# A change to a kernel

A Trainium2 kernel in raw Bass for eight cores. Each change is traced through the code before it is run; then its result is given, and at the end why.

## The inputs

The reference program's inputs, by name, type and shape, before any split over the cores:

~~~text
L0_attn_x: float32 [8, 2048, 1024]
L0_attn_W_kv: float32 [1024, 256]
L0_attn_g_kv: float32 [256]
L0_attn_W_kdec: float32 [256, 1024]
L0_attn_W_vdec: float32 [256, 1024]
L0_attn_W_q: float32 [1024, 512]
L0_attn_W_qdec: float32 [512, 1024]
L0_attn_W_krope: float32 [1024, 512]
L0_attn_W_qrope: float32 [512, 512]
L0_attn_W_o: float32 [1024, 1024]
L0_ffn_wqkv: float32 [2, 1024, 1536]
L0_ffn_q_scale: float32 [2, 64]
L0_ffn_k_scale: float32 [2, 64]
L0_ffn_wo: float32 [2, 512, 1024]
L0_ffn_ln_g: float32 [2, 1024]
L0_ffn_ln_b: float32 [2, 1024]
L0_ffn_w1: float32 [2, 1024, 5460]
L0_ffn_b1: float32 [2, 5460]
L0_ffn_w2: float32 [2, 2730, 1024]
L0_ffn_b2: float32 [2, 1024]
~~~

## The kernel

This version passes the check below. Parts that the changes do not touch are left out, as marked.

~~~python
import itertools
import numpy as np
import ml_dtypes
import concourse.bass as bass
import concourse.mybir as mybir
from concourse.bass_utils import run_bass_kernel_spmd
F32 = mybir.dt.float32
BF16 = mybir.dt.bfloat16
AF = mybir.ActivationFunctionType
ALU = mybir.AluOpType
AX = mybir.AxisListType
T = 2048
D = 1024
NCH = 8
MLA_SCALE = 1.0 / float(np.sqrt(96.0))
HID = 2730
NHC = 22
GA_ROW = 64
WINDOW = 512
QK_SCALE = 8.0
NEG = -1.0e30
SLACK = 60.0
def _host_constants():
# ... lines 24 to 46 left out
    c["c_rope"] = np.stack([np.tile(np.cos(fr), (8, 1)),
                            np.concatenate([np.tile(-np.sin(fr), (4, 1)), np.tile(np.sin(fr), (4, 1))])]
# ... lines 49 to 63 left out
def vap(h, col_off, dims):
    a = h if isinstance(h, bass.AP) else h.ap()
    return bass.AP(a.tensor, a.offset + col_off, [list(a.ap[0])] + [list(d) for d in dims])
def build_program():
    nc = bass.Bass("TRN2", target_bir_lowering=False)
    sems = {}
    def S(name):
        if name not in sems:
            sems[name] = nc.alloc_semaphore(name=name)
        return sems[name]
    xT_in = nc.dram_tensor("xT", [D, T], F32, kind="ExternalInput").ap()
    out_t = nc.dram_tensor("out", [D, T], F32, kind="ExternalOutput").ap()
# ... lines 76 to 83 left out
    W = {k: nc.dram_tensor(k, v, F32, kind="ExternalInput").ap() for k, v in wshapes.items()}
    C = {}
    for k, arr in _host_constants().items():
        dt = BF16 if arr.dtype == ml_dtypes.bfloat16 else F32
        C[k] = nc.dram_tensor(k, list(arr.shape), dt, kind="ExternalInput").ap()
    kc_hbm = nc.dram_tensor("kc_scratch", [8, 128, T], BF16, kind="Internal").ap()
    qx_hbm = nc.dram_tensor("qx_scratch", [8, 128, T], BF16, kind="Internal").ap()
    kr_hbm = nc.dram_tensor("kr_scratch", [4, 128, T], BF16, kind="Internal").ap()
    qr_hbm = nc.dram_tensor("qr_scratch", [4, 128, T], BF16, kind="Internal").ap()
    v_hbm = nc.dram_tensor("v_scratch", [16, 128, 1024], BF16, kind="Internal").ap()
    at_hbm = nc.dram_tensor("at_scratch", [D, T], BF16, kind="Internal").ap()
    P1 = nc.alloc_psum_tensor("P1", [128, 2048], F32)
    P2 = nc.alloc_psum_tensor("P2", [128, 1024], F32)
    P3 = nc.alloc_psum_tensor("P3", [128, 1024], F32)
    def bank(q):
        if q < 4:
            return P1[:, q * 512:(q + 1) * 512]
        if q < 6:
            return P2[:, (q - 4) * 512:(q - 3) * 512]
        return P3[:, (q - 6) * 512:(q - 5) * 512]
    def region(off, size, names):
        out, end = [], off + size
        for nm, shape, dt in names:
            out.append(nc.alloc_sbuf_tensor_at(nm, list(shape), dt, offset=off))
            off += int(np.prod(shape[1:])) * mybir.dt.size(dt)
        assert off <= end, (names[0][0], off, end)
        return out
    CO_AT = (nc.sbuf_base + 63) & ~63
    id_bf, mask2, bones, sel, onesf, pcol, bnd, tri = region(CO_AT, 2688, [
        ("id_bf", [128, 128], BF16), ("mask2", [128, 256], BF16), ("bones", [128, 64], BF16),
        ("sel", [128, 128], BF16), ("onesf", [128, 128], F32), ("pcol", [128, 152], F32),
        ("bnd", [128, 24], F32), ("tri", [128, 128], BF16)])
    Y_AT = CO_AT + 2688
    XB_AT = Y_AT + 65600
# ... lines 118 to 120 left out
    QW_AT = R3_AT + 16384
    WO_AT = QW_AT + 24576
# ... lines 123 to 161 left out
    (QW,) = region(QW_AT, 24576, [("QW", [128, 8 * 1536], BF16)])
    (WO,) = region(WO_AT, 8192, [("WO", [128, 4 * 1024], BF16)])
# ... lines 164 to 183 left out
    def xbsh(c, lo, n):
        o = c * (T + 1) + lo + (0 if c >= 4 else 1)
        return XB[:, o:o + n]
    def xbc(c, lo, n):
        o = c * (T + 1) + lo + 1
        return XB[:, o:o + n]
    fplan = []
    fwait = []
    def fput(ev):
        fplan.append(ev)
        for it in fwait:
            it[0] -= 1
        while fwait and min(fwait)[0] <= 0:
            it = min(fwait)
            fwait.remove(it)
            fplan.append(it[2])
    def flater(units, ev):
        fwait.append([units, len(fplan) + 0.01 * len(fwait), ev])
    def f_stats(b):
        fplan.append(("lsum0", b))
        fplan.append(("lst0", b))
    def f_first(b, norm):
        for i, ev in enumerate((("kv", b, 0), ("kv", b, 1), ("qc", b, 0), ("qc", b, 1), ("qc", b, 2),
                                ("kvs", b), ("qc", b, 3))):
            fput(ev)
            if norm is not None and i in (2, 6):
                fplan.append(("lap0", norm, i // 4))
        for m in range(4):
            fput(("kr", b, m))
            flater(2, ("rad", "kr", b, m))
            if norm is not None and m % 2:
                fplan.append(("lap0", norm, 2 + m // 2))
        flater(3, ("nb", 0, b))
    def f_second(b, norm):
        for m in range(4):
            fput(("qr", b, m))
            flater(2, ("rad", "qr", b, m))
            if norm is not None:
                fplan.append(("lap0", norm, m))
        flater(3, ("nb", 1, b))
# ... lines 224 to 237 left out
    def f_content(ty, ms):
        for m in ms:
            for b in range(4):
                fput((("kc", "qx")[ty], m, b))
            flater(6, ("nb", 2 + ty, m))
    def f_v(g):
        for tt in range(16):
            fput(("v", g, tt))
# ... lines 246 to 253 left out
    while fwait:
        it = min(fwait)
        fwait.remove(it)
        fplan.append(it[2])
# ... lines 258 to 262 left out
    for ev in fplan:
# ... lines 264 to 272 left out
        elif k in ("kr", "qr"):
            r = rope_no[ev] = len(rope_no)
            done = [("rt_v", r + 1)]
        elif k in ("kc", "qx"):
# ... lines 277 to 287 left out
    FU = len(sems_of)
    nb_use = [fuse[ev] for ev in fplan if ev[0] == "nb"]
    def nb_pieces(ev):
        ty, i = ev[1], ev[2]
        if ty < 2:
            return [(("kr", "qr")[ty], i, m) for m in range(4)]
        return [(("kc", "qx")[ty - 2], i, b) for b in range(4)]
    group_of = {}
    for ev in fplan:
        if ev[0] == "nb":
            for j, pc_ in enumerate(nb_pieces(ev)):
                group_of[pc_] = (nb_no[ev], j)
    def nb_col(ev):
        ty, i = ev[1], ev[2]
        return (0, 4, 8, 16)[ty] + i
    ph_heads = {(0, 0): (0, 1, 2, 3, 4), (0, 1): (5, 6), (1, 0): (7, 8, 9, 10), (1, 1): (11, 12, 13, 14, 15)}
    ph_slots = {(0, 0): 80, (0, 1): 44, (1, 0): 80, (1, 1): 80}
    mitems = []
    for ph in ((0, 0), (0, 1), (1, 0), (1, 1)):
        for h in ph_heads[ph]:
            for qb in range(4):
                for kp in range(2 * qb + 2):
                    mitems.append((h, qb, kp))
    m_last = {}
    for i, (h, qb, kp) in enumerate(mitems):
        m_last[4 * h + qb] = i
    def m_tiles(i):
        h, qb, kp = mitems[i]
        out = []
        for q in range(2):
            kt = 2 * kp + q
            q0 = max(0, 128 * (kt - 4 * qb))
            out.append((kt, q0, 512 - q0, 512 if q else q0, kt >= 4 * qb))
        return out
# ... lines 322 to 326 left out
    NIT = len(items)
# ... lines 328 to 330 left out
    def item_parts(n):
        w, p, j = items[n]
        if w == 0:
            return ([(0, 0, 512, 0)], [(1, 128, 384, 128), (3, 384, 128, 0)], [(2, 256, 256, 256)])[j]
        if j == 0:
            return [(4 * w - 1, 0, 512, 0)]
        if j == 1:
            return [(4 * w, 0, 512, 0)]
        q = j - 2
        return [(4 * w - 4 + q, 0, 128 * (q + 1), 0),
                (4 * w + q + 1, 128 * (q + 1), 384 - 128 * q, 128 * (q + 1))]
    def item_mask(n):
        w, p, j = items[n]
        if w == 0:
            return ((0, 128, 1), (0, 128, 2), (256, 128, 1))[j]
        if j == 0:
            return (384, 0, 1)
        if j == 1:
            return (0, 128, 1)
        return (128 * (j - 2), 0, 2)
    def item_cols(n):
        return (256, 512) if items[n][0] == 0 and items[n][2] == 2 else (0, 512)
# ... lines 353 to 355 left out
    def put(ev, dt):
        clock[0] += dt
        plan.append(ev)
        drop()
    def drop():
        while late and min(late)[0] <= clock[0]:
            it = min(late)
            late.remove(it)
            clock[0] += it[3]
            plan.append(it[2])
    def later(after, ev, dt):
        late.append((clock[0] + after, len(plan) + 0.001 * len(late), ev, dt))
    def qk_units(b, t):
        for c in range(4):
            put(("qk", b, t, c), 1.75)
            if c == 3:
                later(3.5, ("nrm", b, t), 0.3)
                base = 7.0 if t == 0 else 13.0
                later(base, ("rope", b, t), 0.0)
                for cc in range(4):
                    later(base + 7.0 + 0.9 * cc, ("bc", b, t, cc), 0.25)
            yield None
    def v_units(b):
        for i in range(4):
            put(("v", b, i), 1.75)
            if b == 3 and i == 3:
                ln_units(0, 0.5)
            yield None
# ... lines 384 to 386 left out
    def ln_units(b, after):
        for nm, i, dt in ln_steps:
            later(after + dt, (nm, b) if i is None else (nm, b, i), 2.2 if nm == "lst" else 0.0)
    def wo_units(b):
        for m in range(8):
            put(("wo", b, m), 0.9)
            yield None
        if b == 1:
            ready = [it[0] for it in late if it[2] == ("lax", 0, 3)]
            ln_units(1, max([1.0] + [r - clock[0] + 0.1 for r in ready]))
# ... lines 397 to 402 left out
    def flush(w):
        for it in sorted(late):
            if it[2][0] in ("nrm", "rope", "bc") and it[2][1] <= w:
                late.remove(it)
                plan.append(it[2])
# ... lines 408 to 450 left out
    def ln_list(b):
        return [(nm, b) if i is None else (nm, b, i) for nm, i, dt in ln_steps]
    ln2, ln3 = ln_list(2), ln_list(3)
    s2_ln = {0: ln2[0:3], 1: ln2[3:5], 2: ln2[5:7], 4: ln2[7:8], 5: ln2[8:10], 6: ln2[10:12], 7: ln2[12:14],
             8: ln2[14:16], 9: ln3[0:3], 10: ln3[3:5], 11: ln3[5:7], 13: ln3[7:8], 14: ln3[8:10],
             15: ln3[10:12], 16: ln3[12:14], 17: ln3[14:16], 18: [("mld", None)]}
    w2_parts = (0, 4, 8, 13, 17, 22)
    mi = 0
    s2_plan = {}
    for ly in range(2):
        out = s2_plan[ly] = []
        lo_head = ph_heads[(ly, 0)][0]
        hi_head = ph_heads[(ly, 1)][-1]
        for hh in range(2):
            for hc in range(NHC):
                for blk in range(2):
                    if hh == 0:
                        for ev in s2_ln.get(2 * hc + blk, ()):
                            if ev[0] == "mld":
                                out += [("mld", lo_head), ("mld", lo_head + 1)]
                            else:
                                out.append(ev)
                    out.append(("w1", hh, hc, blk))
                if hc + 4 < NHC:
                    out.append(("d_w1", hh, hc + 4))
                if hc == 16:
                    out.append(("d_w2", hh, 0))
                if hc == 18:
                    out.append(("d_w2", hh, 1))
            hs = ph_heads[(ly, hh)]
            n1 = mi + sum(20 for h in hs)
            first, slots_n = mi, ph_slots[(ly, hh)]
            sc_done, av_done = mi, mi
            def m_av(i):
                out.append(("mav", i))
                h, qb, kp = mitems[i]
                if m_last[4 * h + qb] == i:
                    out.append(("mnm", 4 * h + qb))
                    if qb == 3 and h + 2 <= hi_head:
                        out.append(("mld", h + 2))
                    if qb == 3 and h in (11, 13):
                        out.append(("att", h // 2, None))
                    if h == 15:
                        out.append(("att", 7, qb))
            if (ly, hh) == (1, 1):
                out.append(("d_wom",))
            for slot in range(80):
                j, q = divmod(slot, 5)
                if (ly, hh) == (1, 1) and slot == 5:
                    out += [("att", c, None) for c in range(5)]
                m, blk = divmod(j, 2)
                if q == 0 and blk == 0:
                    if hh == 0 and m >= 4:
                        out.append(("d_w1", 1, m - 4))
                    if m >= 1 and m + 1 < 8:
                        out.append(("d_w2", hh, m + 1))
                out.append(("w2p", hh, m, blk, q) if q < 4 else ("w2", hh, m, blk))
                want = min(n1, first + (n1 - first) * (slot + 1) // slots_n)
                while sc_done < want:
                    out.append(("msc", sc_done))
                    if sc_done > first:
                        out.append(("mmk", sc_done - 1))
                    sc_done += 1
                    if sc_done == n1:
                        out.append(("mmk", n1 - 1))
                    if sc_done - av_done > 2:
                        m_av(av_done)
                        av_done += 1
                if sc_done == n1 and av_done < n1:
                    while av_done < n1:
                        m_av(av_done)
                        av_done += 1
                    if (ly, hh) == (0, 1):
                        out.append(("d_next",))
            mi = n1
    base_plan = plan
    plans = [base_plan + s2_plan[0], base_plan + s2_plan[1]]
    use = {}
    use_done = []
    for ev in plans[0]:
        if ev[0] in ("qk", "nrm", "bc", "v", "wo"):
            use[ev] = len(use_done)
            use_done.append(ev)
# ... lines 534 to 537 left out
    FB = len(use_done)
# ... lines 539 to 558 left out
    NST = 120
    def w1_step(hh, hc, blk):
        return 60 * hh + 2 * hc + blk
    def w2_step(hh, m, blk):
        return 60 * hh + 44 + 2 * m + blk
    mk_no = {}
    for i, (h, qb, kp) in enumerate(mitems):
        if kp >= 2 * qb:
            mk_no[i] = len(mk_no)
    ph_items, ph_blocks = {}, {}
    cnt_i = cnt_b = 0
    for ph in ((0, 0), (0, 1), (1, 0), (1, 1)):
        cnt_i += 20 * len(ph_heads[ph])
        cnt_b += 4 * len(ph_heads[ph])
        ph_items[ph], ph_blocks[ph] = cnt_i, cnt_b
    def after_front(e):
        e.wait_ge(S("fr_pe"), FU)
        e.wait_ge(S("nb_v"), 24)
        e.wait_ge(S("ce_a"), 32)
        e.wait_ge(S("ce_v"), 32)
        e.wait_ge(S("va_a"), 32)
        e.wait_ge(S("va_v"), 32)
# ... lines 581 to 586 left out
    def tensor_program(e):
        for ev in fplan:
# ... lines 589 to 685 left out
            elif kind == "nb":
# ... lines 687 to 699 left out
                mm.then_inc(S("fr_pe"), 1)
        e.wait_ge(S("bf_v"), 4)
        for i in range(4):
            e.transpose(P1[0:1, i * 128:(i + 1) * 128], nbm[:, 28 + i:29 + i],
                        id_f32[:, :]).then_inc(S("bf_pe"), 1)
        for u in range(FU - 4, FU):
            for nm, cnt in sems_of[u]:
                e.wait_ge(S(nm), cnt)
        e.wait_ge(S("bf_v"), 5)
        for l in range(2):
            e.wait_ge(S("qkvw"), 32 * (l + 1))
            for ev in plans[l]:
                kind = ev[0]
                if ev in use or kind == "lst":
                    u = use[ev] if ev in use else use[ev + (0,)]
                    if bank_free[u] is not None:
                        nm, per, cnt = bank_free[u]
                        e.wait_ge(S(nm), per * l + cnt)
                    elif l:
                        e.wait_ge(S("s2_v"), NST * l)
                    pf = P3[:, (u % 2) * 512:(u % 2) * 512 + 512]
                if kind == "qk":
                    b, t, c = ev[1:]
                    if t == 0 and c == 0:
                        if l == 0:
                            e.wait_ge(S("xc_a"), 16)
                            e.wait_ge(S("g0"), 16)
                        else:
                            e.wait_ge(S("xw_a"), (15, 16, 31, 32)[b])
                    for k in range(8):
                        o = k * 1536 + 512 * (1 - t) + c * 128
                        mm = e.matmul(pf, QW[:, o:o + 128], xbsh(k, b * 512, 512),
                                      start=(k == 0), stop=(k == 7))
                    mm.then_inc(S("fb_pe"), 1)
                elif kind == "v":
                    b, i = ev[1:]
                    for k in range(8):
                        mm = e.matmul(pf, xbsh(k, (4 * b + i) * 128, 128),
                                      QW[:, k * 1536 + 1024:k * 1536 + 1536],
                                      start=(k == 0), stop=(k == 7))
                    mm.then_inc(S("fb_pe"), 1)
                elif kind == "nrm":
                    b, t = ev[1:]
                    e.wait_ge(S("sq_g"), 32 * l + 8 * b + 4 * t + 4)
                    for c in range(4):
                        o = c * T + b * 512
                        mm = e.matmul(pf[32 * c:32 * c + 32, :], bones[:, 0:32],
                                      qkf[t][:, o:o + 512], start=True, stop=True)
                    mm.then_inc(S("fb_pe"), 1)
                elif kind == "bc":
# ... lines 750 to 752 left out
                    e.matmul(pf, sel[32 * c:32 * c + 32, :], rs[t][32 * c:32 * c + 32, :],
                             start=True, stop=True).then_inc(S("fb_pe"), 1)
                elif kind == "wo":
                    b, m = ev[1:]
                    e.wait_ge(S("wo"), 16 * (l + 1))
                    e.wait_ge(S("on_v"), 32 * l + 8 * (b + 1))
                    for p in range(4):
# ... lines 760 to 763 left out
                elif kind == "sc":
# ... lines 765 to 770 left out
                    elif l:
                        e.wait_ge(S("mx_a"), ph_items[0, 1])
                        e.wait_ge(S("mo_v"), ph_blocks[0, 1])
                    o = (n % 2) * 1024
                    parts = item_parts(n)
# ... lines 776 to 811 left out
                elif kind == "lst":
                    b = ev[1]
                    e.wait_ge(S("ls_g"), 4 * l + b + 1)
                    e.matmul(pf, onesf[:, :], acc_s[:, :], start=True, stop=True).then_inc(S("fb_pe"), 1)
                    u1 = use[("lst", b, 1)]
                    nm, per, cnt = bank_free[u1]
                    e.wait_ge(S(nm), per * l + cnt)
                    e.wait_ge(S("lq_v"), 4 * (4 * l + b + 1))
                    e.matmul(P3[:, (u1 % 2) * 512:(u1 % 2) * 512 + 512], onesf[:, :], acc_q[:, 0:512],
                             start=True, stop=True).then_inc(S("fb_pe"), 1)
                elif kind == "w1":
                    hh, hc, blk = ev[1:]
                    i = 2 * hc + blk
                    if i >= 3:
                        e.wait_ge(S("s2_v"), NST * l + w1_step(hh, 0, 0) + i - 2)
                    elif hh == 0:
                        e.wait_ge(S("ex_a"), NIT * (l + 1))
                        e.wait_ge(S("on_v"), 32 * (l + 1))
                    else:
                        e.wait_ge(S("mx_a"), ph_items[l, 0])
                        e.wait_ge(S("mo_v"), ph_blocks[l, 0])
                    ch = NHC * (2 * l + hh) + hc
                    e.wait_ge(S(f"w1s{ch % 4}"), 16 * (ch // 4 + 1))
                    tb = 2 * hh + blk
                    if hc == 0:
                        e.wait_ge(S("la_a"), 32 * l + 8 * (tb + 1))
                    nm_ = 128 if hc < NHC - 1 else HID - 128 * (NHC - 1)
                    wb = W1R[ch % 4]
                    for q in range(2 if hc < NHC - 1 else 1):
                        mw = 128 if hc < NHC - 1 else GA_ROW + nm_
                        for k in range(8):
                            mm = e.matmul(bank(2 * (i % 3) + q)[0:mw, :],
                                          wb[:, k * 256 + q * 128:k * 256 + q * 128 + mw],
                                          xbc(k, tb * 512, 512), start=(k == 0), stop=(k == 7))
                    mm.then_inc(S("w1_pe"), 1)
                elif kind in ("w2p", "w2"):
                    hh, m, blk = ev[1:4]
                    j = 2 * m + blk
                    q = ev[4] if kind == "w2p" else 4
                    ch = 8 * (2 * l + hh) + m
                    if q == 0:
                        if j == 0:
                            e.wait_ge(S("s2_v"), NST * l + w1_step(hh, NHC - 1, 1) + 1)
                        if j >= 2:
                            e.wait_ge(S("s2_v"), NST * l + w2_step(hh, 0, 0) + j - 1)
                        elif hh == 0:
                            e.wait_ge(S("lm_v"), 8 * (l + 1))
                        e.wait_ge(S(f"w2s{ch % 2}"), 16 * (ch // 2 + 1))
                    for k in range(w2_parts[q], w2_parts[q + 1]):
                        kp = 128 if k < NHC - 1 else HID - 128 * (NHC - 1)
                        mm = e.matmul(bank(6 + j % 2), W2R[ch % 2][0:kp, k * 128:k * 128 + 128],
                                      mid[0:kp, k * 1024 + blk * 512:k * 1024 + blk * 512 + 512],
                                      start=(k == 0), stop=(k == NHC - 1))
                    if q == 4:
                        mm.then_inc(S("w2_pe"), 1)
                    if l == 0 and hh == 0 and j == 0 and q == 0:
                        e.wait_ge(S("bf_v"), 10)
                        e.matmul(bank(4)[:, 0:1], onesf[0:1, :], bnd[0:1, 18:19], start=True,
                                 stop=True).then_inc(S("bb_pe"), 1)
                        e.wait_ge(S("bb_v"), 1)
                elif kind == "msc":
                    i = ev[1]
                    h, qb, kp = mitems[i]
                    if qb == 0 and kp == 0:
                        e.wait_ge(S(f"hd{h % 2}"), 112 * (h // 2 + 1))
                    if i >= 2:
                        e.wait_ge(S("mx_a"), i - 1)
                    o = (i % 2) * 1024
                    for kt, q0, nq, col, diag in m_tiles(i):
                        mm = e.matmul(P1[:, o + col:o + col + nq], kh[h % 2][:, kt * 128:kt * 128 + 128],
                                      qh[h % 2][:, qb * 512 + q0:qb * 512 + 512],
                                      start=True, stop=True)
                    mm.then_inc(S("msc_pe"), 1)
                elif kind == "mav":
                    i = ev[1]
# ... lines 887 to 917 left out
    def vector_program(e):
# ... lines 919 to 921 left out
        e.wait_ge(S("bd_v"), 1)
        e.tensor_tensor(out=qkn[:, :], in0=qkb[:, :], in1=qkn[:, :], op=ALU.max).then_inc(S("bd_v"), 1)
        e.wait_ge(S("bd_v"), 2)
        e.reduce_max(out=bnd[:, 0:4], in_=vap(qkn, 0, [(64, 4), (1, 64)]), axis=AX.X).then_inc(S("bd_v"), 1)
        e.wait_ge(S("bd_v"), 3)
        e.tensor_tensor(out=bnd[:, 4:6], in0=bnd[:, 0:2], in1=bnd[:, 2:4], op=ALU.mult).then_inc(S("bd_v"), 1)
        e.wait_ge(S("bd_v"), 4)
        e.tensor_scalar(out=bnd[:, 4:6], in0=bnd[:, 4:6], scalar1=-8.1, scalar2=SLACK,
                        op0=ALU.mult, op1=ALU.add).then_inc(S("bd_v"), 1)
        e.wait_ge(S("bd_v"), 5)
        e.tensor_scalar(out=bnd[:, 4:6], in0=bnd[:, 4:6], scalar1=0.0, scalar2=None,
                        op0=ALU.min).then_inc(S("bd_v"), 1)
        for ev in fplan:
            kind = ev[0]
# ... lines 936 to 992 left out
            elif kind in ("kc", "qx"):
# ... lines 994 to 996 left out
                if i % 2:
# ... lines 998 to 1005 left out
                    e.wait_ge(S("ce_v"), i // 2 + 1)
                    e.wait_ge(S("fr_pe"), nb_use[max(G - 2, 7)] + 1)
                    e.tensor_tensor(out=sqs[G % 2][:, j * 512:(j + 1) * 512], in0=dst, in1=dst,
                                    op=ALU.mult).then_inc(S("cq_v"), 1)
# ... lines 1010 to 1021 left out
            elif kind == "nb":
                cc = nb_col(ev)
                e.wait_ge(S("fr_pe"), u + 1)
                e.reduce_max(out=nbm[:, cc:cc + 1], in_=pf, axis=AX.X).then_inc(S("nb_v"), 1)
        e.wait_ge(S("nb_v"), 24)
        for i, (lo, n) in enumerate(((0, 4), (4, 4), (8, 8), (16, 8))):
            e.reduce_max(out=nbm[:, 28 + i:29 + i], in_=nbm[:, lo:lo + n], axis=AX.X).then_inc(S("bf_v"), 1)
        e.wait_ge(S("bf_pe"), 4)
        e.reduce_max(out=bnd[0:1, 8:12], in_=vap(P1[0:1, 0:512], 0, [(128, 4), (1, 128)]),
                     axis=AX.X).then_inc(S("bf_v"), 1)
        e.wait_ge(S("bf_v"), 5)
        e.tensor_tensor(out=bnd[0:1, 12:14], in0=bnd[0:1, 8:10], in1=bnd[0:1, 10:12],
                        op=ALU.add).then_inc(S("bf_v"), 1)
        e.wait_ge(S("bf_v"), 6)
        e.tensor_tensor(out=bnd[0:1, 14:15], in0=bnd[0:1, 12:13], in1=bnd[0:1, 13:14],
                        op=ALU.mult).then_inc(S("bf_v"), 1)
        e.wait_ge(S("bf_v"), 7)
        e.tensor_scalar(out=bnd[0:1, 14:15], in0=bnd[0:1, 14:15], scalar1=1.02, scalar2=None,
                        op0=ALU.mult).then_inc(S("bf_v"), 1)
        e.wait_ge(S("bf_a"), 2)
        e.tensor_scalar(out=bnd[0:1, 17:18], in0=bnd[0:1, 16:17], scalar1=-MLA_SCALE, scalar2=SLACK,
                        op0=ALU.mult, op1=ALU.add).then_inc(S("bf_v"), 1)
        e.wait_ge(S("bf_v"), 9)
        e.tensor_scalar(out=bnd[0:1, 18:19], in0=bnd[0:1, 17:18], scalar1=0.0, scalar2=None,
                        op0=ALU.min).then_inc(S("bf_v"), 1)
        after_front(e)
        for l in range(2):
            pc = l * 72
            for ev in plans[l]:
# ... lines 1051 to 1063 left out
                elif kind == "nrm":
                    b, t = ev[1:]
                    i = 8 * l + 2 * b + t
                    e.tensor_scalar(out=pf, in0=pf, scalar1=1e-24, scalar2=None,
                                    op0=ALU.max).then_inc(S("nm_v"), 1)
                elif kind == "rope":
                    b, t = ev[1:]
# ... lines 1071 to 1125 left out
                elif kind == "lst":
# ... lines 1127 to 1130 left out
                    e.tensor_scalar(out=mu[:, :], in0=P3[:, (u0 % 2) * 512:(u0 % 2) * 512 + 512],
                                    scalar1=1.0 / D, scalar2=None, op0=ALU.mult).then_inc(S("lm_v"), 1)
                    e.wait_ge(S("lm_v"), 2 * i + 1)
                    if i:
                        e.wait_ge(S("lz_g"), 4 * i)
# ... lines 1136 to 1139 left out
                    e.scalar_tensor_tensor(out=rstd[:, :], in0=P3[:, (u1 % 2) * 512:(u1 % 2) * 512 + 512],
                                           scalar=1.0 / D, in1=rstd[:, :], op0=ALU.mult,
                                           op1=ALU.subtract).then_inc(S("lm_v"), 1)
                elif kind == "lap":
                    b, q = ev[1:]
# ... lines 1145 to 1148 left out
                    e.tensor_tensor(out=sqr[:, (q % 2) * 1024:(q % 2) * 1024 + 1024],
                                    in0=vap(y, o, [(T + 1, 2), (1, 512)]),
                                    in1=vap(mu, 0, [(0, 2), (1, 512)]),
                                    op=ALU.subtract).then_inc(S("ld_v"), 1)
                elif kind == "w1":
                    hh, hc, blk = ev[1:]
                    i = 2 * hc + blk
                    nm_ = 128 if hc < NHC - 1 else HID - 128 * (NHC - 1)
                    e.wait_ge(S("gl_a"), 88 * l + 44 * hh + i + 1)
                    e.scalar_tensor_tensor(
                        out=mid[0:nm_, hc * 1024 + blk * 512:hc * 1024 + blk * 512 + 512],
                        in0=bank(2 * (i % 3))[0:nm_, :], scalar=pcol[0:nm_, pc + 24 + hc:pc + 25 + hc],
                        in1=glu[i % 2][0:nm_, :], op0=ALU.add, op1=ALU.mult).then_inc(S("s2_v"), 1)
                elif kind == "w2":
                    hh, m, blk = ev[1:]
                    j = 2 * m + blk
                    o = m * (T + 1) + 1 + hh * 1024 + blk * 512
                    e.wait_ge(S("w2_pe"), 32 * l + 16 * hh + j + 1)
                    e.scalar_tensor_tensor(
                        out=y[:, o:o + 512], in0=bank(6 + j % 2), scalar=pcol[:, pc + 16 + m:pc + 17 + m],
                        in1=y[:, o:o + 512], op0=ALU.add, op1=ALU.add).then_inc(S("s2_v"), 1)
                elif kind == "w2p" and (l, ev) == (0, ("w2p", 0, 0, 0, 0)):
                    e.wait_ge(S("bb_pe"), 1)
                    e.tensor_copy(out=bnd[:, 20:21], in_=bank(4)[:, 0:1]).then_inc(S("bb_v"), 1)
                elif kind == "mmk" and ev[1] in mk_no:
                    i = ev[1]
                    lo = m_tiles(i)[0][3]
                    e.wait_ge(S("mx_a"), i + 1)
                    pt = vap(pm[i % 3], lo, [(512 - lo, 2), (1, 128)])
                    e.tensor_tensor(out=pt, in0=pt, in1=vap(tri, 0, [(0, 2), (1, 128)]),
                                    op=ALU.mult).then_inc(S("mk_v"), 1)
                elif kind == "mnm":
                    n = ev[1]
# ... lines 1182 to 1193 left out
    def scalar_program(e):
        e.dma_start(out=onesf[:, :], in_=C["c_onesf"]).then_inc(S("c_on"), 16)
        e.dma_start(out=pcol[:, 0:149], in_=W["par"]).then_inc(S("c_par"), 16)
        e.dma_start(out=qkb[:, :], in_=W["qkb"]).then_inc(S("qkb"), 16)
# ... lines 1198 to 1200 left out
        for ev in fplan:
# ... lines 1202 to 1272 left out
            elif kind == "v":
                g, tt = ev[1:]
                i = v_no[ev]
                if i % 2 == 0:
# ... lines 1277 to 1281 left out
                    e.copy(out=vap(vst, tt * 64, [(1024, 4), (1, 64)]),
                           in_=pf[:, 0:256]).then_inc(S("va_a"), 1)
        e.wait_ge(S("bf_v"), 8)
        e.activation(out=bnd[0:1, 15:16], in_=bnd[0:1, 14:15], func=AF.Ln, bias=pcol[0:1, 148:149],
                     scale=1.0).then_inc(S("bf_a"), 1)
# ... lines 1287 to 1290 left out
        for l in range(2):
            pc = l * 72
            for ev in plans[l]:
# ... lines 1294 to 1314 left out
                elif kind == "sc":
# ... lines 1316 to 1320 left out
                    e.activation(out=vap(PB[n % 3], c0, [(512, 2), (1, c1 - c0)]),
                                 in_=vap(P1, (n % 2) * 1024 + c0, [(512, 2), (1, c1 - c0)]),
                                 func=AF.Exp, bias=bnd[:, 4 + l:5 + l], scale=1.0).then_inc(S("ex_a"), 1)
                elif kind == "nm":
                    pw = ev[1]
# ... lines 1326 to 1350 left out
                elif kind == "lst":
                    b = ev[1]
                    i = 4 * l + b
                    e.wait_ge(S("lm_v"), 2 * i + 2)
                    e.activation(out=rstd[:, :], in_=rstd[:, :], func=AF.Ln, bias=pcol[:, 146:147],
                                 scale=1.0).then_inc(S("ll_a"), 1)
# ... lines 1357 to 1369 left out
                elif kind == "w1":
# ... lines 1371 to 1374 left out
                    if i >= 2:
                        e.wait_ge(S("s2_v"), NST * l + w1_step(hh, 0, 0) + i - 1)
                    if hc < NHC - 1:
                        gate, g0 = bank(2 * (i % 3) + 1), 0
# ... lines 1379 to 1383 left out
                elif kind == "w2" and l == 0:
                    hh, m, blk = ev[1:]
                    o = m * (T + 1) + 1 + hh * 1024 + blk * 512
                    e.wait_ge(S("s2_v"), w2_step(hh, m, blk) + 1)
                    e.copy(out=XB[:, o:o + 512], in_=y[:, o:o + 512]).then_inc(S("xw_a"), 1)
                elif kind == "msc":
# ... lines 1390 to 1395 left out
                    if i == 0:
                        e.wait_ge(S("bb_v"), 1)
                    e.activation(out=pm[i % 3][:, lo:hi],
                                 in_=P1[:, (i % 2) * 1024 + lo:(i % 2) * 1024 + hi], func=AF.Exp,
                                 bias=bnd[:, 20:21], scale=MLA_SCALE).then_inc(S("mx_a"), 1)
                elif kind == "mnm":
                    n = ev[1]
# ... lines 1403 to 1408 left out
                    e.activation(out=dm[:, :], in_=dm[:, :], func=AF.Exp, bias=0.0,
                                 scale=-1.0).then_inc(S("md_a"), 1)
        e.wait_ge(S("s2_v"), 2 * NST)
        for i in range(32):
            blk, m = divmod(i, 8)
# ... lines 1414 to 1416 left out
    def gpsimd_program(e):
# ... lines 1418 to 1431 left out
        for ev in fplan:
            kind = ev[0]
            if kind in ("kr", "qr"):
# ... lines 1435 to 1444 left out
                    e.wait_ge(S("rq_v"), r - 3)
                e.tensor_tensor(out=fst[r % 4][:, :], in0=t1b[r % 3][:, :], in1=rotb[r % 3][:, :],
                                op=ALU.add).then_inc(S("ra_g"), 1)
                if ev == ("qr", 2, 0):
                    e.wait_ge(S("n0s_pe"), 16)
                    e.dma_start(out=wqdec[:, :], in_=W["wqdech"]).then_inc(S("wqdec"), 16)
                elif ev == ("qr", 3, 0):
                    e.wait_ge(S("fr_pe"), fuse[("kr", 3, 3)] + 1)
                    e.wait_ge(S("n0d_v"), 32)
                    for q in range(2):
                        e.dma_start(out=QW[:, q * 6144:(q + 1) * 6144],
                                    in_=W["wqkvh"][0, :, q * 6144:(q + 1) * 6144]).then_inc(S("qkvw"), 16)
            elif kind in ("kc", "qx"):
                m, b = ev[1:]
                i = piece_no[ev]
                if i % 2 == 0:
                    G, j = group_of[ev]
                    src = cst[(i // 4) % 3][:, b * 512:(b + 1) * 512]
                    e.wait_ge(S("ce_a"), i // 2 + 1)
                    e.wait_ge(S("fr_pe"), nb_use[max(G - 2, 7)] + 1)
                    e.wait_ge(S("rt_v"), 32)
                    e.tensor_tensor(out=sqs[G % 2][:, j * 512:(j + 1) * 512], in0=src, in1=src,
                                    op=ALU.mult).then_inc(S("cq_g"), 1)
        after_front(e)
        e.dma_start(out=WO[:, :], in_=W["woh"][0]).then_inc(S("wo"), 16)
        for l in range(2):
            if l:
                e.wait_ge(S("s2_v"), NST * l)
            e.memset(vap(VT, 64, [(192, 48), (1, 64)]), 1.0).then_inc(S("vn_g"), 1)
            for ev in plans[l]:
# ... lines 1475 to 1527 left out
                elif kind == "d_w2":
                    hh, m = ev[1:]
                    ch = 8 * (2 * l + hh) + m
                    if m < 2 and hh == 0:
                        e.wait_ge(S("sc_pe"), NIT * (l + 1))
                    if ch >= 2:
                        e.wait_ge(S("w2_pe"), 2 * (ch - 1))
                    e.dma_start(out=W2R[ch % 2][:, :], in_=W["w2h"][l, m]
                                ).then_inc(S(f"w2s{ch % 2}"), 16)
                elif kind == "mld" and ev[1] in (0, 7):
                    e.wait_ge(S("la_a"), 32 * (l + 1))
                    for j in range(2):
                        mo = e.memset(vap(vh[j], 64, [(128, 16), (1, 64)]), 1.0)
                    mo.then_inc(S("mon_g"), 1)
                elif kind == "d_next":
                    e.wait_ge(S("mav_pe"), ph_items[0, 1])
                    e.wait_ge(S("mo_v"), ph_blocks[0, 1])
                    for q in range(2):
                        e.dma_start(out=QW[:, q * 6144:(q + 1) * 6144],
                                    in_=W["wqkvh"][1, :, q * 6144:(q + 1) * 6144]
                                    ).then_inc(S("qkvw"), 16)
                    e.dma_start(out=WO[:, :], in_=W["woh"][1]).then_inc(S("wo"), 16)
                elif kind == "d_wom":
                    e.wait_ge(S("w1_pe"), 176)
                    e.dma_start(out=WOM[:, :], in_=W["womh"]).then_inc(S("wom"), 16)
        for i in range(32):
            blk, m = divmod(i, 8)
            o = m * (T + 1) + 1 + blk * 512
            e.wait_ge(S("fm_v"), i + 1)
            e.wait_ge(S(f"xl{i % 4}"), 16 * (i // 4 + 1))
            if i >= 4:
# ... lines 1559 to 1561 left out
    def sync_program(e):
# ... lines 1563 to 1576 left out
        for ev in fplan:
# ... lines 1578 to 1602 left out
        for l in range(2):
            if l:
                e.wait_ge(S("s2_v"), NST * l)
            for b in range(4):
                if b:
# ... lines 1608 to 1616 left out
                        e.wait_ge(S("sw"), 64 * i)
                    for q in range(4):
                        s0, d0 = (32, 0, 96, 64)[q], (0, 32, 64, 96)[q]
                        e.dma_start(out=rot[d0:d0 + 32, :], in_=raw[t][s0:s0 + 32, :]).then_inc(S("sw"), 16)
            for ev in s2_plan[l]:
                kind = ev[0]
                if kind == "mld":
                    h = ev[1]
                    j = h % 2
                    if h in (0, 1, 7, 8):
                        e.wait_ge(S("la_a"), 32 * (l + 1))
                        e.wait_ge(S("mon_g"), l + 1)
                    if h >= 2:
                        e.wait_ge(S("mav_pe"), 20 * (h - 1))
                        e.wait_ge(S(f"hd{j}"), 112 * (h // 2))
                    for dst, hc_, hr_ in ((kh, kc_hbm, kr_hbm), (qh, qx_hbm, qr_hbm)):
                        e.dma_start(out=dst[j][0:64, :], in_=hc_[h // 2, (h % 2) * 64:(h % 2) * 64 + 64, :]
                                    ).then_inc(S(f"hd{j}"), 16)
                        for q in range(2):
# ... lines 1636 to 1679 left out
    return nc
def _rows(a, n):
    m = a.shape[1]
    return np.ascontiguousarray(a.reshape(n, 128, m).transpose(1, 0, 2).reshape(128, n * m))
def _host_layout(inputs):
# ... lines 1685 to 1689 left out
    m["wkvh"] = _rows(a["W_kv"], 8)
    m["wqh"] = _rows(a["W_q"], 8)
    perm = np.arange(512).reshape(4, 4, 2, 16).transpose(0, 2, 1, 3).reshape(-1)
    m["wkropeh"] = _rows(a["W_krope"][:, perm], 8)
    m["wqropeh"] = _rows(a["W_qrope"][:, perm], 4)
    m["wkdech"] = _rows(a["W_kdec"], 2)
    m["wvdech"] = _rows(a["W_vdec"], 2)
    m["wqdech"] = _rows(a["W_qdec"], 4)
    m["womh"] = _rows(a["W_o"], 8)
    m["wqkvh"] = np.stack([_rows(g["wqkv"][l], 8) for l in range(2)])
    m["woh"] = np.stack([_rows(g["wo"][l], 4) for l in range(2)])
    pad = NHC * 128 - HID
    w1 = np.pad(g["w1"].reshape(2, D, 2, HID), ((0, 0), (0, 0), (0, 0), (0, pad)))
    w1 = w1.reshape(2, 8, 128, 2, NHC, 128).transpose(0, 4, 2, 1, 3, 5)
    w1 = w1.copy()
    w1[:, NHC - 1, :, :, 0, GA_ROW:] = w1[:, NHC - 1, :, :, 1, :128 - GA_ROW]
    m["w1h"] = np.ascontiguousarray(w1.reshape(2, NHC, 128, 8 * 256))
    w2 = np.pad(g["w2"], ((0, 0), (0, pad), (0, 0))).reshape(2, NHC, 128, 8, 128)
    m["w2h"] = np.ascontiguousarray(w2.transpose(0, 3, 2, 1, 4).reshape(2, 8, 128, NHC * 128))
    b1 = np.pad(g["b1"].reshape(2, 2, HID), ((0, 0), (0, 0), (0, pad)))
    b1[:, 1, (NHC - 1) * 128 + GA_ROW:] = b1[:, 1, (NHC - 1) * 128:NHC * 128 - GA_ROW]
    cols = []
    for l in range(2):
        for v, n in ((g["ln_g"][l], 8), (g["ln_b"][l], 8), (g["b2"][l], 8), (b1[l, 0], NHC), (b1[l, 1], NHC)):
            cols.append(v.reshape(n, 128).T)
        for v in (g["q_scale"][l], g["k_scale"][l]):
            cols.append(np.tile(v, 2)[:, None])
            cols.append(np.tile(np.roll(v, 32), 2)[:, None])
    cols.append(a["g_kv"].reshape(2, 128).T)
    cols.append(np.tile(np.array([[1e-5, 1e-6, 1e-30]], dtype=np.float32), (128, 1)))
# ... lines 1720 to 1723 left out
def kernel(**inputs):
    consts = _host_constants()
    nc = build_program()
    shared = _host_layout(inputs)
    in_maps = []
    for core in range(8):
        m = {"xT": np.ascontiguousarray(np.asarray(inputs["L0_attn_x"][core], dtype=np.float32).T)}
        m.update(shared)
        m.update(consts)
        in_maps.append(m)
    res = run_bass_kernel_spmd(nc, in_maps, core_ids=list(range(8)))
    return np.stack([np.asarray(res.results[c]["out"]).T for c in range(8)], axis=0)
~~~

## The check

Each version is built for the chip and then run in the instruction-level simulator with its race detector on. The run must end, and the outputs must be finite and agree with the reference within bounds. A version can fail by a data race, a semaphore race, a deadlock, NaN or inf, wrong values, a read of memory that it has not written, or a refusal by the build. The simulator fills memory that was never written with NaN and refuses most reads of bytes that still belong to an earlier tile. The race detector takes semaphore waits and drains, with what follows from them, as order. Queue order serves between TensorE's matmuls and transposes, except in the row-tile case below; on another engine it does not order a compute instruction's write after an earlier compute instruction's read, whatever the distance. It also counts as data races, when nothing orders them, two engines on one PSUM bank and 32-partition quadrant, reads included; two matmuls from different row tiles of one tiling mode into one bank and quadrant; and two Pool instructions in which different Q7 cores both read or both write the same 16 partitions, the cores being counted from each operand's start partition. A wait on an engine's compute instruction covers its earlier compute instructions. Most reads of SBUF or PSUM bytes last written under another tensor's name are refused, padding included.

## Change 1, to the kernel above

~~~diff
--- before.py
+++ after.py
@@ -300,8 +300,9 @@
     def nb_col(ev):
         ty, i = ev[1], ev[2]
         return (0, 4, 8, 16)[ty] + i
-    ph_heads = {(0, 0): (0, 1, 2, 3, 4), (0, 1): (5, 6), (1, 0): (7, 8, 9, 10), (1, 1): (11, 12, 13, 14, 15)}
-    ph_slots = {(0, 0): 80, (0, 1): 44, (1, 0): 80, (1, 1): 80}
+    ph_heads = {(0, 0): (0, 1, 2, 3, 4), (0, 1): (5,), (1, 0): (6, 7, 8, 9, 10), (1, 1): (11, 12, 13, 14, 15)}
+    ph_slots = {(0, 0): 78, (0, 1): 20, (1, 0): 78, (1, 1): 78}
+    ph_first = (0, 6)
     mitems = []
     for ph in ((0, 0), (0, 1), (1, 0), (1, 1)):
         for h in ph_heads[ph]:
@@ -460,7 +461,7 @@
     for ly in range(2):
         out = s2_plan[ly] = []
         lo_head = ph_heads[(ly, 0)][0]
-        hi_head = ph_heads[(ly, 1)][-1]
+        hi_head = (ph_heads[(ly, 0)] + ph_heads[(ly, 1)])[-1]
         for hh in range(2):
             for hc in range(NHC):
                 for blk in range(2):
@@ -500,12 +501,12 @@
                     out += [("att", c, None) for c in range(5)]
                 m, blk = divmod(j, 2)
                 if q == 0 and blk == 0:
+                    if m >= 1 and m + 1 < 8:
+                        out.append(("d_w2", hh, m + 1))
                     if hh == 0 and m >= 4:
                         out.append(("d_w1", 1, m - 4))
-                    if m >= 1 and m + 1 < 8:
-                        out.append(("d_w2", hh, m + 1))
                 out.append(("w2p", hh, m, blk, q) if q < 4 else ("w2", hh, m, blk))
-                want = min(n1, first + (n1 - first) * (slot + 1) // slots_n)
+                want = min(n1, first + (n1 - first) * max(0, slot - 1) // slots_n)
                 while sc_done < want:
                     out.append(("msc", sc_done))
                     if sc_done > first:
@@ -520,8 +521,8 @@
                     while av_done < n1:
                         m_av(av_done)
                         av_done += 1
-                    if (ly, hh) == (0, 1):
-                        out.append(("d_next",))
+                if (ly, hh) == (0, 1) and slot in (30, 40, 50, 60):
+                    out.append(("d_next", slot // 10 - 3))
             mi = n1
     base_plan = plan
     plans = [base_plan + s2_plan[0], base_plan + s2_plan[1]]
@@ -565,9 +566,11 @@
     for i, (h, qb, kp) in enumerate(mitems):
         if kp >= 2 * qb:
             mk_no[i] = len(mk_no)
-    ph_items, ph_blocks = {}, {}
+    ph_items, ph_blocks, ph_first_item = {}, {}, {}
     cnt_i = cnt_b = 0
     for ph in ((0, 0), (0, 1), (1, 0), (1, 1)):
+        if ph_heads[ph]:
+            ph_first_item[ph] = cnt_i
         cnt_i += 20 * len(ph_heads[ph])
         cnt_b += 4 * len(ph_heads[ph])
         ph_items[ph], ph_blocks[ph] = cnt_i, cnt_b
@@ -707,7 +710,6 @@
                 e.wait_ge(S(nm), cnt)
         e.wait_ge(S("bf_v"), 5)
         for l in range(2):
-            e.wait_ge(S("qkvw"), 32 * (l + 1))
             for ev in plans[l]:
                 kind = ev[0]
                 if ev in use or kind == "lst":
@@ -726,16 +728,20 @@
                             e.wait_ge(S("g0"), 16)
                         else:
                             e.wait_ge(S("xw_a"), (15, 16, 31, 32)[b])
+                    if b == 0 and c == 0:
+                        e.wait_ge(S(f"qkvw{t}"), 16 * (l + 1))
                     for k in range(8):
-                        o = k * 1536 + 512 * (1 - t) + c * 128
+                        o = t * 4096 + k * 512 + c * 128
                         mm = e.matmul(pf, QW[:, o:o + 128], xbsh(k, b * 512, 512),
                                       start=(k == 0), stop=(k == 7))
                     mm.then_inc(S("fb_pe"), 1)
                 elif kind == "v":
                     b, i = ev[1:]
+                    if b == 0 and i == 0:
+                        e.wait_ge(S("qkvw2"), 16 * (l + 1))
                     for k in range(8):
                         mm = e.matmul(pf, xbsh(k, (4 * b + i) * 128, 128),
-                                      QW[:, k * 1536 + 1024:k * 1536 + 1536],
+                                      QW[:, 8192 + k * 512:8192 + k * 512 + 512],
                                       start=(k == 0), stop=(k == 7))
                     mm.then_inc(S("fb_pe"), 1)
                 elif kind == "nrm":
@@ -844,19 +850,25 @@
                                           wb[:, k * 256 + q * 128:k * 256 + q * 128 + mw],
                                           xbc(k, tb * 512, 512), start=(k == 0), stop=(k == 7))
                     mm.then_inc(S("w1_pe"), 1)
+                    if (l, ev) == (0, ("w1", 0, 12, 0)):
+                        e.wait_ge(S("bf_v"), 10)
+                        e.wait_ge(S("lm_v"), 8)
+                        e.matmul(bank(6)[:, 0:1], onesf[0:1, :], bnd[0:1, 18:19], start=True,
+                                 stop=True).then_inc(S("bb_pe"), 1)
                 elif kind in ("w2p", "w2"):
                     hh, m, blk = ev[1:4]
                     j = 2 * m + blk
                     q = ev[4] if kind == "w2p" else 4
                     ch = 8 * (2 * l + hh) + m
                     if q == 0:
-                        if j == 0:
-                            e.wait_ge(S("s2_v"), NST * l + w1_step(hh, NHC - 1, 1) + 1)
                         if j >= 2:
                             e.wait_ge(S("s2_v"), NST * l + w2_step(hh, 0, 0) + j - 1)
                         elif hh == 0:
                             e.wait_ge(S("lm_v"), 8 * (l + 1))
+                            e.wait_ge(S("bb_v"), 1)
                         e.wait_ge(S(f"w2s{ch % 2}"), 16 * (ch // 2 + 1))
+                    if m == 0:
+                        e.wait_ge(S("s2_v"), NST * l + w1_step(hh, w2_parts[q + 1] - 1, blk) + 1)
                     for k in range(w2_parts[q], w2_parts[q + 1]):
                         kp = 128 if k < NHC - 1 else HID - 128 * (NHC - 1)
                         mm = e.matmul(bank(6 + j % 2), W2R[ch % 2][0:kp, k * 128:k * 128 + 128],
@@ -864,16 +876,14 @@
                                       start=(k == 0), stop=(k == NHC - 1))
                     if q == 4:
                         mm.then_inc(S("w2_pe"), 1)
-                    if l == 0 and hh == 0 and j == 0 and q == 0:
-                        e.wait_ge(S("bf_v"), 10)
-                        e.matmul(bank(4)[:, 0:1], onesf[0:1, :], bnd[0:1, 18:19], start=True,
-                                 stop=True).then_inc(S("bb_pe"), 1)
-                        e.wait_ge(S("bb_v"), 1)
                 elif kind == "msc":
                     i = ev[1]
                     h, qb, kp = mitems[i]
                     if qb == 0 and kp == 0:
                         e.wait_ge(S(f"hd{h % 2}"), 112 * (h // 2 + 1))
+                    for hf in range(2):
+                        if (l, hf) in ph_first_item and ph_first_item[l, hf] == i:
+                            e.wait_ge(S("s2_v"), NST * l + w1_step(hf, NHC - 1, 1) + 1)
                     if i >= 2:
                         e.wait_ge(S("mx_a"), i - 1)
                     o = (i % 2) * 1024
@@ -1159,6 +1169,9 @@
                         out=mid[0:nm_, hc * 1024 + blk * 512:hc * 1024 + blk * 512 + 512],
                         in0=bank(2 * (i % 3))[0:nm_, :], scalar=pcol[0:nm_, pc + 24 + hc:pc + 25 + hc],
                         in1=glu[i % 2][0:nm_, :], op0=ALU.add, op1=ALU.mult).then_inc(S("s2_v"), 1)
+                    if (l, ev) == (0, ("w1", 0, 12, 0)):
+                        e.wait_ge(S("bb_pe"), 1)
+                        e.tensor_copy(out=bnd[:, 20:21], in_=bank(6)[:, 0:1]).then_inc(S("bb_v"), 1)
                 elif kind == "w2":
                     hh, m, blk = ev[1:]
                     j = 2 * m + blk
@@ -1167,9 +1180,6 @@
                     e.scalar_tensor_tensor(
                         out=y[:, o:o + 512], in0=bank(6 + j % 2), scalar=pcol[:, pc + 16 + m:pc + 17 + m],
                         in1=y[:, o:o + 512], op0=ALU.add, op1=ALU.add).then_inc(S("s2_v"), 1)
-                elif kind == "w2p" and (l, ev) == (0, ("w2p", 0, 0, 0, 0)):
-                    e.wait_ge(S("bb_pe"), 1)
-                    e.tensor_copy(out=bnd[:, 20:21], in_=bank(4)[:, 0:1]).then_inc(S("bb_v"), 1)
                 elif kind == "mmk" and ev[1] in mk_no:
                     i = ev[1]
                     lo = m_tiles(i)[0][3]
@@ -1451,9 +1461,9 @@
                 elif ev == ("qr", 3, 0):
                     e.wait_ge(S("fr_pe"), fuse[("kr", 3, 3)] + 1)
                     e.wait_ge(S("n0d_v"), 32)
-                    for q in range(2):
-                        e.dma_start(out=QW[:, q * 6144:(q + 1) * 6144],
-                                    in_=W["wqkvh"][0, :, q * 6144:(q + 1) * 6144]).then_inc(S("qkvw"), 16)
+                    for q in range(3):
+                        e.dma_start(out=QW[:, q * 4096:(q + 1) * 4096],
+                                    in_=W["wqkvh"][0, :, q * 4096:(q + 1) * 4096]).then_inc(S(f"qkvw{q}"), 16)
             elif kind in ("kc", "qx"):
                 m, b = ev[1:]
                 i = piece_no[ev]
@@ -1534,19 +1544,21 @@
                         e.wait_ge(S("w2_pe"), 2 * (ch - 1))
                     e.dma_start(out=W2R[ch % 2][:, :], in_=W["w2h"][l, m]
                                 ).then_inc(S(f"w2s{ch % 2}"), 16)
-                elif kind == "mld" and ev[1] in (0, 7):
+                elif kind == "mld" and ev[1] == ph_first[l]:
                     e.wait_ge(S("la_a"), 32 * (l + 1))
                     for j in range(2):
                         mo = e.memset(vap(vh[j], 64, [(128, 16), (1, 64)]), 1.0)
                     mo.then_inc(S("mon_g"), 1)
                 elif kind == "d_next":
+                    q = ev[1]
                     e.wait_ge(S("mav_pe"), ph_items[0, 1])
                     e.wait_ge(S("mo_v"), ph_blocks[0, 1])
-                    for q in range(2):
-                        e.dma_start(out=QW[:, q * 6144:(q + 1) * 6144],
-                                    in_=W["wqkvh"][1, :, q * 6144:(q + 1) * 6144]
-                                    ).then_inc(S("qkvw"), 16)
-                    e.dma_start(out=WO[:, :], in_=W["woh"][1]).then_inc(S("wo"), 16)
+                    if q < 3:
+                        e.dma_start(out=QW[:, q * 4096:(q + 1) * 4096],
+                                    in_=W["wqkvh"][1, :, q * 4096:(q + 1) * 4096]
+                                    ).then_inc(S(f"qkvw{q}"), 16)
+                    else:
+                        e.dma_start(out=WO[:, :], in_=W["woh"][1]).then_inc(S("wo"), 16)
                 elif kind == "d_wom":
                     e.wait_ge(S("w1_pe"), 176)
                     e.dma_start(out=WOM[:, :], in_=W["womh"]).then_inc(S("wom"), 16)
@@ -1623,7 +1635,7 @@
                 if kind == "mld":
                     h = ev[1]
                     j = h % 2
-                    if h in (0, 1, 7, 8):
+                    if h in (ph_first[l], ph_first[l] + 1):
                         e.wait_ge(S("la_a"), 32 * (l + 1))
                         e.wait_ge(S("mon_g"), l + 1)
                     if h >= 2:
@@ -1696,7 +1708,8 @@
     m["wvdech"] = _rows(a["W_vdec"], 2)
     m["wqdech"] = _rows(a["W_qdec"], 4)
     m["womh"] = _rows(a["W_o"], 8)
-    m["wqkvh"] = np.stack([_rows(g["wqkv"][l], 8) for l in range(2)])
+    m["wqkvh"] = np.stack([np.concatenate([_rows(np.ascontiguousarray(g["wqkv"][l][:, o:o + 512]), 8)
+                                           for o in (512, 0, 1024)], axis=1) for l in range(2)])
     m["woh"] = np.stack([_rows(g["wo"][l], 4) for l in range(2)])
     pad = NHC * 128 - HID
     w1 = np.pad(g["w1"].reshape(2, D, 2, HID), ((0, 0), (0, 0), (0, 0), (0, pad)))
~~~

### Trace

1. Hunks in order.
 - `ph_heads`, `ph_slots`, `ph_first`: item and block counts per phase, the first heads.
 - `hi_head`: last head taken from both halves of a layer.
 - Slot loop: d_w2 goes before d_w1; `want` lags; `d_next` becomes four events at slots 30 to 60.
 - `ph_first_item`: first item of each phase.
 - TensorE: `qkvw` splits into qkvw0..2; QW column offsets change.
 - TensorE w1: the bb matmul moves from bank 4 to bank 6, at ("w1",0,12,0).
 - TensorE w2p/w2: the wait for all of w1 becomes one per part; bb_v wait added. msc: a new s2_v wait.
 - VectorE: the copy into `bnd[:, 20:21]` moves to the same w1 event, from bank 6.
 - gpsimd: QW DMAs in three pieces, `ph_first` for the ones memset, indexed d_next.
 - sync: mld condition by `ph_first`. Host: wqkvh in three blocks.

2. Phase counts. Items per phase are 100, 20, 100, 100, so `ph_items` is 100, 120, 220, 320, `ph_blocks` is 20, 24, 44, 64, and `ph_first_item` is 0, 100, 120, 220. Does every phase emit all its items? With 78 slots: slots 0 and 1 give want = first; slot 2 gives 100*1//78 = 1; slot 40 gives 3900//78 = 50; slot 79 gives 7800//78 = 100. Phase (0,1): slot 21 gives 20*20//20 = 20. The tail `while av_done < n1` drains the last mavs in the same slot. All 320 items are emitted.

3. Head loads. Layer 0 emits mld 0 and 1, then h+2 after heads 0..3, that is 2..5, with hi_head = 5. Layer 1 emits 6, 7, then 8..15. For h = 6, sync waits `mav_pe` 20*5 = 100 (head 4, the last user of slot 0, ends at item 99) and hd0 at 112*3 (heads 0, 2, 4). For h = 7, it waits 120 and hd1 at 336. TensorE waits hd0 at 112*4 for head 6. Heads 6 and 7 also take `la_a` 64 and `mon_g` 2, and gpsimd emits its memset at `ev[1] == ph_first[l]`, which is 6. Is kh or vh overwritten while QW of layer 1 could share those bytes? The la_a 64 wait is kept for the first load of each slot. No head is missed, none loaded twice.

4. att order. `att` 0..4 at slot 5 of (1,1) needs heads 0..9; phase (1,0) ends with head 10. att 5 follows head 11, 6 follows 13, and 7 follows the blocks of 15. Every att still follows its heads.

5. d_next. At slots 30, 40, 50, 60 of (0,1), index slot//10-3 = 0..3. gpsimd waits `mav_pe` 120 and `mo_v` 24. TensorE has its last mav in the plan at slot 21, so does gpsimd block d_w2 that TensorE needs for it? d_w2(1,4) at slot 30 is appended before d_next 0, and the mavs lie before both. No cycle. The WO DMA is index 3 and TensorE waits `wo` 16*(l+1). The waits are the same kind as the single event had, with the new counts covering head 5, the last of layer 0.

6. QW layout. Host blocks are in the order 512, 0, 1024, each `_rows` of [1024, 512], so element (k, j) lies at block*4096 + k*512 + j, and the row stays 12288. TensorE reads `t * 4096 + k * 512 + c * 128`: t = 0 formerly read 512*(1-0) = 512, block 0; t = 1 read 0, block 1. For k = 7, t = 1, c = 3 the read ends at 4096+3584+512 = 8192. v reads 8192 + k*512, ending at 12288. The values match.

7. QW waits. Each `qkvw{q}` gets 16 per layer, with one DMA in flight; the Trainium skill says only the full 16 means the data landed, and TensorE waits 16*(l+1). qk waits at b == 0, c == 0 per t, v at b = 0, i = 0. Later blocks follow on the same queue after that wait. The order of b in lines 408 to 450 is left out; `xw_a` thresholds (15, 16, 31, 32)[b], waited per b, and per-b ln plans agree with b = 0 first. Any further wait on the old name in after_front or sync would be in left-out lines.

8. bb matmul. Who last used bank 6? P3 halves serve `pf`, and lst writes both. s2_ln puts ln3 at indices 9 to 17, while ("w1",0,12,0) is index 24, so lst of b = 3 has been issued earlier. VectorE increments lm_v twice per lst (scalar waits 2*i+2), the second on the op that reads the u1 half. TensorE waits lm_v 8 = four lsts, so no VectorE read of bank 6 or 7 is open. `bf_v` 10 covers `bnd[0:1,18:19]`. The matmul writes 128 partitions, one column; operands are the same fp32 as before.

9. bb readers. VectorE waits `bb_pe` 1, then copies bank 6 to `bnd[:, 20:21]`, bb_v 1. The next writer of bank 6 is w2p j = 0, which waits bb_v 1 under `elif hh == 0`; j = 0 takes that branch. Meanwhile TensorE writes w1 into banks 0..5 only. Scalar waits bb_v at msc i == 0. Can it deadlock? VectorE stands after w1 i = 24 until TensorE issues the bb matmul, which directly follows that w1's matmuls and needs only lst results and `bf_v` 10, both of which VectorE has passed. Its row tile differs in extent from full matmuls into bank 6, but both neighbours are separated by VectorE waits.

10. w2p waits. For m = 0, TensorE waits `w1_step(hh, w2_parts[q+1]-1, blk)+1`. hh = 0, blk 0: q = 0 reads hc 0..3 and waits 6+0+1 = 7, exactly the op of (3, 0); q = 1 reads 4..7, waits 15; q = 4 reads up to 21, waits 43. blk 1 q = 4 waits 44. m ≥ 1 comes after this. s2_v rises in VectorE plan order, so each read of `mid` has its writer counted.

11. What did the removed wait also cover? Bank 6 for hh = 1: j = 14 of hh = 0 is counted at 59, and j = 0 now waits 60+7 = 67. Bank 7: j = 15 counts 60, and 68 is waited. Layer 1 hh = 0 takes lm_v 16 and 127 > 120. Banks 0..5 for the first msc: before, full w1 was waited at j = 0; now msc item 0, 100, 120, 220 waits w1_step(hf, 21, 1)+1 = 44, 104, 164, 224. The last VectorE w1 op follows the gl_a of its gate, so scalar reads are over too. mav into P2 follows msc on TensorE. Closed by the `ph_first_item[l, hf] == i` line.

12. Return to w1. hh = 1 waits mx_a 100 or 220 and mo_v 20 or 44 before writing P1 and P2, and layer 1's sc waits 120 and 24. These match step 2.

13. d_w2 before d_w1: at m, ch-2 = m-1 in the phase, waiting w2_pe 2*(ch-1), reached after w2 of m-1 completes. d_w1(1, m-4) refills after hh = 0's w1 work, already issued. Neither blocks the other.

14. Weighing. No fault was found. The riskiest new access is the first msc into P1 after w2p no longer waits for w1; the s2_v wait at `ph_first_item` closes it. Next is the bb matmul in bank 6, closed by lm_v 8 and bb_v 1. What remains open is the unseen lines, such as another use of `qkvw` or head-number constants. The forecast is a pass.

Verdict before the run: it passes the check (chance of passing: 86 in 100).

### Result

The version passed the check.

## Why change 1 passed

A near version failed with a data race:

~~~text
PsumBankConflict: PSUM bank conflict (core 0): DVE READ(P2) and the earlier PE WRITE(P2) both use PSUM bank 4, partitions 0-31, and nothing orders them: the earlier instruction is PE instruction #2745 and engine DVE is only synchronized with PE instructions through #2724.
Prior Instruction I-4069 :  PE Matmult out=[dt.float32@P2_set:[[1024, 128], [1, 1]]] in=[dt.float32@bnd_49_set+18:[[24, 1], [1, 1]], dt.float32@onesf_47_set:[[128, 1], [1, 128]]] start_tensor_calc=True stop_tensor_calc=True tile_size=(32, 128) tile_position=(0, 0)  update:S[bb_pe]++1
[cut]
~~~

From that version to this one (the hunks that bear on the fault; 11 others are left out):

~~~diff
--- before.py
+++ after.py
@@ -847,4 +851,9 @@
                                           xbc(k, tb * 512, 512), start=(k == 0), stop=(k == 7))
                     mm.then_inc(S("w1_pe"), 1)
+                    if (l, ev) == (0, ("w1", 0, 12, 0)):
+                        e.wait_ge(S("bf_v"), 10)
+                        e.wait_ge(S("lm_v"), 8)
+                        e.matmul(bank(6)[:, 0:1], onesf[0:1, :], bnd[0:1, 18:19], start=True,
+                                 stop=True).then_inc(S("bb_pe"), 1)
                 elif kind in ("w2p", "w2"):
                     hh, m, blk = ev[1:4]
@@ -857,4 +866,5 @@
                         elif hh == 0:
                             e.wait_ge(S("lm_v"), 8 * (l + 1))
+                            e.wait_ge(S("bb_v"), 1)
                         e.wait_ge(S(f"w2s{ch % 2}"), 16 * (ch // 2 + 1))
                     if m == 0:
@@ -867,9 +877,4 @@
                     if q == 4:
                         mm.then_inc(S("w2_pe"), 1)
-                    if l == 0 and hh == 0 and j == 0 and q == 0:
-                        e.wait_ge(S("bf_v"), 10)
-                        e.matmul(bank(4)[:, 0:1], onesf[0:1, :], bnd[0:1, 18:19], start=True,
-                                 stop=True).then_inc(S("bb_pe"), 1)
-                        e.wait_ge(S("bb_v"), 1)
                 elif kind == "msc":
                     i = ev[1]
@@ -1165,4 +1170,7 @@
                         in0=bank(2 * (i % 3))[0:nm_, :], scalar=pcol[0:nm_, pc + 24 + hc:pc + 25 + hc],
                         in1=glu[i % 2][0:nm_, :], op0=ALU.add, op1=ALU.mult).then_inc(S("s2_v"), 1)
+                    if (l, ev) == (0, ("w1", 0, 12, 0)):
+                        e.wait_ge(S("bb_pe"), 1)
+                        e.tensor_copy(out=bnd[:, 20:21], in_=bank(6)[:, 0:1]).then_inc(S("bb_v"), 1)
                 elif kind == "w2":
                     hh, m, blk = ev[1:]
@@ -1173,7 +1181,4 @@
                         out=y[:, o:o + 512], in0=bank(6 + j % 2), scalar=pcol[:, pc + 16 + m:pc + 17 + m],
                         in1=y[:, o:o + 512], op0=ALU.add, op1=ALU.add).then_inc(S("s2_v"), 1)
-                elif kind == "w2p" and (l, ev) == (0, ("w2p", 0, 0, 0, 0)):
-                    e.wait_ge(S("bb_pe"), 1)
-                    e.tensor_copy(out=bnd[:, 20:21], in_=bank(4)[:, 0:1]).then_inc(S("bb_v"), 1)
                 elif kind == "mmk" and ev[1] in mk_no:
                     i = ev[1]
~~~

The bias broadcast matmul could most easily have broken. It writes one PSUM column over 128 partitions and needs a bank with no open reader. The near version wrote `bank(4)[:, 0:1]` after part 0 of the first w2p. By then the kept `if m == 0` line had waited only for `w1_step(0, 3, 0) + 1` = 7, and the w1 step i = 43 before it for 43 - 2 = 41, which covers steps 0 to 40. The w1 step i = 41 also uses bank 4, since 2 * (41 % 3) = 4, and VectorE may still read it.

The message does not name the reading instruction. It is likely the i = 41 `scalar_tensor_tensor`: steps 42 and 43 take 8 matmuls each, part 0 takes 4 and the broadcast 1. That makes 21, and 2745 - 2724 = 21. In the kernel before the change, the j == 0 wait for 44 w1 steps protected bank 4.

Here the broadcast goes to bank 6 after ("w1", 0, 12, 0). `e.wait_ge(S("lm_v"), 8)` closes the layer-norm reads there, and `e.wait_ge(S("bb_v"), 1)` holds w2p until the copy is done. The message and the PSUM page agree on the rule: two engines on one bank and quadrant need an order.

The trace in hindsight. Steps 8 and 9 decided it: lm_v 8 is four lsts at two increments each, and bb_v 1 stands before the first w2p write to bank 6. Steps 10 and 11 count the shortened w1 waits correctly (7, 15, 43, 44; 44, 104, 164, 224), but do not say that the old bank 4 placement would have raced with i = 41. Step 7 relied on left-out lines for the order of b and for other uses of `qkvw`; step 11 placed mav in P2, whose lines are also left out. The pass settles both doubts for the simulator. Chip behaviour was not run.

To carry over. When a wait for all of a producer phase is split into waits per part, recount every other access it ordered, above all a small matmul that borrows a PSUM bank which another engine may still be reading.
